# A change to a kernel

A Trainium2 kernel in raw Bass. Each change is traced through the code before it is run; then its result is given, and at the end why.

## The inputs

From the reference program:

~~~python
kernel_name = 'mk_prb_d1_jaxref_r8_d2275f'
_drawn_inputs = setup_inputs
def setup_inputs(seed: int=0):
    np.random.seed(seed)
    _w = jnp.asarray
    def _L0_attn_setup():
        import jax, jax.numpy as jnp
        import numpy as np
        B, S, E, H = (2, 256, 128, 8)
        DH = E // H
        F = DH // 2
        key = jax.random.key(seed)
        ks = jax.random.split(key, 7)
        sc = E ** (-0.5)
        return {'x': jax.random.normal(ks[0], (B, S, E), dtype=jnp.float32), 'Wq': jax.random.normal(ks[1], (E, E), dtype=jnp.float32) * sc, 'Wk': jax.random.normal(ks[2], (E, E), dtype=jnp.float32) * sc, 'Wv': jax.random.normal(ks[3], (E, E), dtype=jnp.float32) * sc, 'norm_w': jnp.ones((H, DH), dtype=jnp.float32), 'Wo': jax.random.normal(ks[4], (E, E), dtype=jnp.float32) * sc, 'bo': jnp.zeros((E,), dtype=jnp.float32), 'diff_weight': jnp.float32(0.2)}
    _L0_attn_in = _L0_attn_setup()
    def _L0_ffn_setup():
        import jax, jax.numpy as jnp
        import numpy as np
        D_MODEL, FF_DIM = (128, 256)
        N_SHARED, N_ROUTED, TOP_K = (1, 8, 2)
        BATCH, SEQ = (2, 256)
        key = jax.random.key(seed)
        ks = jax.random.split(key, 8)
        init = lambda k, shape: jax.random.normal(k, shape, jnp.float32) * 0.02
        x = jax.random.normal(ks[0], (BATCH, SEQ, D_MODEL), jnp.float32)
        Wg = init(ks[1], (D_MODEL, N_ROUTED))
        Ws1 = init(ks[2], (D_MODEL, FF_DIM))
        Ws3 = init(ks[3], (D_MODEL, FF_DIM))
        Ws2 = init(ks[4], (FF_DIM, D_MODEL))
        We1 = init(ks[5], (N_ROUTED, D_MODEL, FF_DIM))
        We3 = init(ks[6], (N_ROUTED, D_MODEL, FF_DIM))
        We2 = init(ks[7], (N_ROUTED, FF_DIM, D_MODEL))
        return {'x': x, 'Wg': Wg, 'Ws1': Ws1, 'Ws3': Ws3, 'Ws2': Ws2, 'We1': We1, 'We3': We3, 'We2': We2}
    _L0_ffn_in = _L0_ffn_setup()
    _d = {'L0_attn_x': _L0_attn_in['x'], 'L0_attn_Wq': _L0_attn_in['Wq'], 'L0_attn_Wk': _L0_attn_in['Wk'], 'L0_attn_Wv': _L0_attn_in['Wv'], 'L0_attn_norm_w': _L0_attn_in['norm_w'], 'L0_attn_Wo': _L0_attn_in['Wo'], 'L0_attn_bo': _L0_attn_in['bo'], 'L0_attn_diff_weight': _L0_attn_in['diff_weight'], 'L0_ffn_Wg': _L0_ffn_in['Wg'], 'L0_ffn_Ws1': _L0_ffn_in['Ws1'], 'L0_ffn_Ws3': _L0_ffn_in['Ws3'], 'L0_ffn_Ws2': _L0_ffn_in['Ws2'], 'L0_ffn_We1': _L0_ffn_in['We1'], 'L0_ffn_We3': _L0_ffn_in['We3'], 'L0_ffn_We2': _L0_ffn_in['We2']}
    _x0 = _d['L0_attn_x']
    _d['L0_attn_x'] = jax.random.normal(jax.random.fold_in(jax.random.key(seed), 1), (8, 512, 128), dtype=_x0.dtype)
    del _x0
    return _d
def setup_inputs(seed=0):
    import zlib
    import numpy as np
    out = dict(_drawn_inputs(seed))
    spreads = {'L0_attn_norm_w': (1.0, 0.2), 'L0_attn_bo': (0.0, 0.1)}
    factors = {'L0_ffn_Wg': 8.0,
     'L0_ffn_Ws1': 8.0,
     'L0_ffn_Ws3': 8.0,
     'L0_ffn_Ws2': 8.0,
     'L0_ffn_We1': 8.0,
     'L0_ffn_We3': 8.0,
     'L0_ffn_We2': 8.0}
    for name, (base, spread) in spreads.items():
        noise = np.random.default_rng([zlib.crc32(name.encode()), seed]).standard_normal(out[name].shape)
        drawn = base * np.exp(spread * noise) if base else spread * noise
        out[name] = jnp.asarray(drawn.astype(out[name].dtype))
    for name, factor in factors.items():
        out[name] = (out[name] * factor).astype(out[name].dtype)
    return out
~~~

## The kernel

This version passes the check below. Parts that the changes do not touch are left out, as marked.

~~~python
import concourse.bass as bass
from concourse import mybir
from contextlib import ExitStack
def differential_attention_moe_block(
    nc: bass.Bass,
    x_in: bass.AP,
    wqkv: bass.AP,
    wo: bass.AP,
    norm_w: bass.AP,
    bo: bass.AP,
    diff_weight: bass.AP,
    wgate: bass.AP,
    wexp: bass.AP,
    out: bass.AP,
):
    f32 = mybir.dt.float32
    f32r = mybir.dt.float32r
    bf16 = mybir.dt.bfloat16
    i32 = mybir.dt.int32
    ALU = mybir.AluOpType
    ACT = mybir.ActivationFunctionType
    AX = mybir.AxisListType.X
    BATCH, SEQ, D = x_in.shape
    P = 128
    H, DH, MAPS = 8, 16, 2
    FD = DH // MAPS
    HM = H * MAPS
    E = wgate.shape[1]
    FF = 256
    FC = FF // P
    TOPK, SHARED = 2, 1
    QT = SEQ // P
    NT = BATCH * QT
    PARTS, BAND, BANDS = 2, 32, 4
    STEP = PARTS * PARTS
    COLS = HM // BANDS
    HC = COLS // 2
    GROUPS = HM // 4
    QUADS = GROUPS * QT
    SLOTS = BATCH * QUADS
    SCALE = float(FD) ** -0.5
    LN_EPS, RMS_EPS = 1e-5, 2.0 ** -23
    VW, NP = 32, 12
    TOK = 256
    SH_TILES = BATCH * SEQ // TOK
    PIECES = BATCH * SEQ * TOPK // P + E
    RT_TILES = PIECES * P // TOK
    TILES = SH_TILES + RT_TILES
    ROWS = RT_TILES * TOK
    CMAX = BATCH * SEQ // P
    NW = 3
    POST = 7
    LEAD = 11
    RT_AT = [38 + 2 * r for r in range(RT_TILES)]
    SH_AT = [0, 2] + list(range(8, 36, 2))
    TILE_AT = sorted(SH_AT + RT_AT)
    LOAD_Y0 = RT_AT[-1] + 5
    COMBINE_AT = [SLOTS - LEAD + b for b in range(BATCH)]
    NORM_AT = [None, None] + [x - 13 for x in range(2, BATCH)]
    Z_AT = [-7, -3]
    PREFIX_AT = 4
    SCAT0 = 9
    FILLS, FILL_ROWS, FILL_EARLY = 12, 6, 6
    RING4 = 4 * (SLOTS - LEAD)
    W = D + 1
    NX = 4
    q_places, k_places = ((0, 1), (2, 3)), ((0, 2), (1, 3))
    TOKENS = BATCH * SEQ
    xs = nc.dram_tensor("xs", (ROWS, W), f32, kind="Internal").ap()
    yt = nc.dram_tensor("yt", (TOPK * TOKENS + P, D), f32, kind="Internal").ap()
    def tile_at(slot):
        return TILE_AT.index(slot) if slot in TILE_AT else None
    def routed(j):
        return RT_AT.index(TILE_AT[j]) if j is not None and TILE_AT[j] in RT_AT else None
    def shared(j):
        return SH_AT.index(TILE_AT[j]) if j is not None and TILE_AT[j] in SH_AT else None
    def tile_of(r):
        return TILE_AT.index(RT_AT[r])
    def weigh_at(slot):
        even = slot + 2 - slot % 2
        if slot % 2 == 0 or even >= SLOTS or tile_at(even) is not None:
            return even, 1
        return (even, 3) if even % 4 == 0 else (even + 1, 1)
    def rest(slot):
        return 3 if slot >= 0 and slot % 2 == 0 else 1
    def norm_at(slot):
        return NORM_AT.index(slot) if slot in NORM_AT else None
    ctx = ExitStack()
    with ctx:
        def sb(name, shape, dt=f32):
            return ctx.enter_context(nc.sbuf_tensor(name, shape, dt))
        def pb(name):
            return ctx.enter_context(nc.psum_tensor(name, [P, SEQ], f32))
        def sem(name):
            return ctx.enter_context(nc.semaphore(name))
        ident = sb("ident", [P, P])
        ident_b = sb("ident_b", [P, P], bf16)
# ... lines 98 to 113 left out
        xn = sb("xn", [P, NT, W])
# ... lines 115 to 144 left out
        def scratch(at, blocks):
            return wrt_all[:, at * NT * E:(at + blocks) * NT * E].rearrange("p (i e) -> p i e", e=E)
# ... lines 147 to 163 left out
        def y_rows(b):
            if b < BATCH // 2:
                at = TOPK * SEQ * b
                flat = xn[:, :, :].rearrange("p i d -> p (i d)")[:, at:at + TOPK * SEQ]
                return flat.rearrange("p (k t d) -> p k t d", k=TOPK, d=D)
            op = (qop[0] if b < BATCH - 2 else kop[0])[:, b % 2 * TOPK:b % 2 * TOPK + TOPK, :]
            return op.bitcast(f32).rearrange("p k (t d) -> p k t d", d=D)
        gbuf = [y_rows(b) for b in range(BATCH)]
        S = [pb(f"S{i}") for i in range(2)]
        ST = [pb(f"ST{i}") for i in range(2)]
        O = pb("O")
        F = [pb(f"F{i}") for i in range(3)]
        def st_bank(n):
            return ST[n % 2] if n < RING4 or n % 4 < 2 else S[n % 2]
        def s_bank(n):
            return S[n % 2] if n >= 4 * LEAD else (S[0], S[1], ST[0], ST[1], O)[n % 5]
        s_x = [sem(f"x_loaded{b}") for b in range(BATCH)]
        s_wqkv, s_small, s_wsh = sem("wqkv_loaded"), sem("small_loaded"), sem("wsh_loaded")
        s_id, s_idb, s_const, s_half, s_wo = sem("ident_set"), sem("ident_b_set"), sem("const_steps"), sem("half_set"), sem("wo_scaled")
        s_ones, s_v0, s_tri = sem("ones_set"), sem("v_set"), sem("tri_set")
        s_pz, s_fill, s_rset = sem("zero_rows_set"), sem("xs_filled"), sem("route_consts")
        s_ln, s_rstd, s_nb, s_xn, s_bias = sem("ln_steps"), sem("rstd_ready"), sem("nbias_ready"), sem("xn_ready"), sem("bias_added")
        s_xT, s_xTc, s_z, s_eg = sem("xT_ready"), sem("xT_copied"), sem("z_ready"), sem("gate_exp")
        s_wg0, s_zc, s_zt = sem("wg_zeroed"), sem("z_copied"), sem("z_turned")
        s_rt, s_pre, s_pc, s_sc = sem("route_steps"), sem("prefix_ready"), sem("prefix_copied"), sem("xs_scattered")
        s_q, s_k, s_v = sem("q_ready"), sem("k_ready"), sem("v_ready")
        s_q1, s_k1, s_qr, s_kr, s_vc = sem("q_hi"), sem("k_hi"), sem("q_lo"), sem("k_lo"), sem("v_copied")
        s_qf, s_kf = sem("q_full"), sem("k_full")
        s_lay = [sem("op_half0"), sem("op_half1")]
        s_s, s_mx, s_ms, s_mT, s_mc = sem("s_ready"), sem("max_done"), sem("max_parts"), sem("mT_ready"), sem("m_copied")
        s_ml = [sem("m_rows0"), sem("m_rows1")]
        s_st, s_p, s_av, s_oe = sem("st_ready"), sem("probs_ready"), sem("av_done"), sem("O_copied")
        s_ot, s_oc, s_inv, s_un = sem("oT_ready"), sem("o_all_ready"), sem("o_inv_ready"), sem("unpack_steps")
        s_ss, s_rms, s_nT, s_nc, s_pj, s_pd = sem("ss_steps"), sem("rms_ready"), sem("nT_ready"), sem("nT_copied"), sem("proj_ready"), sem("proj_added")
        s_wl = [sem(f"w_loaded{i}") for i in range(NW)]
        s_xl = [sem(f"xs_loaded{i}") for i in range(NX)]
        s_xt, s_xtc = sem("xsT_ready"), sem("xsT_copied")
        s_h1, s_h3, s_th, s_u, s_hid = sem("h1_ready"), sem("h3_ready"), sem("tanh_ready"), sem("u_ready"), sem("hid_ready")
        s_y, s_ysh, s_yc = sem("y_ready"), sem("shared_added"), sem("y_copied")
        s_ids = sem("row_ids_set")
        s_ys = [sem(f"y_scattered{i}") for i in range(2)]
        s_g = [sem(f"gathered{b}") for b in range(BATCH)]
        s_cmb, s_out = sem("combine_steps"), sem("out_stored")
        block = ctx.enter_context(nc.Block())
        LN_A = 9
        R_HOT, R_IDX, R_LOAD, R_STEPS = 14, 33, 36, 41
        R_DVE = {n: n for n in range(14)} | {19: 24, 20: 25} | {n: n + 3 for n in range(29, 41)}
        R_POOL = {n: 4 if n < 19 else 6 for n in (14, 15, 16, 17, 18, 21, 22, 23, 24, 25, 26, 27, 28)}
        def lay_part(engine, par, hf, src, parts, op, a, places):
            for r in places[a]:
                engine.dma_start(op[par][r::STEP, HC * hf:HC * hf + HC, :].bitcast(f32),
                                 parts[src, a, :].bitcast(f32)).then_inc(s_lay[hf], 16)
        @block.sync
        def _(sp):
            def load_x(b):
                sp.dma_start(base[:, QT * b:QT * b + QT, :], x_in[b].rearrange("(t p) d -> p t d", p=P)).then_inc(s_x[b], 16)
            def lay_q(b, hf):
                src = slice(64 * hf, 64 * hf + 64)
                sp.wait_ge(s_q1, b + 1)
                lay_part(sp, b % 2, hf, src, qparts, qop, 0, q_places)
                sp.wait_ge(s_qr, b + 1)
                lay_part(sp, b % 2, hf, src, qparts, qop, 1, q_places)
            def lay_k(b, hf):
                src = slice(64 * hf, 64 * hf + 64)
                sp.wait_ge(s_k1, b + 1)
                lay_part(sp, b % 2, hf, src, kparts, kop, 0, k_places)
                sp.wait_ge(s_kr, b + 1)
                lay_part(sp, b % 2, hf, src, kparts, kop, 1, k_places)
            def lay_half(b, hf):
                lay_q(b, hf)
                lay_k(b, hf)
            def lay_m(n):
                hf = n % 2
                sp.wait_ge(s_mc, n + 1)
                if n >= 2:
                    sp.wait_ge(s_st, 32 * (n - 1))
                for a in range(PARTS):
                    src = a * BANDS * HC
                    sp.dma_start(mop[a::BAND, HC * hf:HC * hf + HC, :].bitcast(f32),
                                 mrows[n % 2][src:src + BANDS * HC, :]).then_inc(s_ml[hf], 16)
            def load_tile(r):
                if r == 0:
                    sp.wait_ge(s_rt, R_LOAD)
                if r >= NW:
                    sp.wait_ge(s_y, tile_of(r - NW) + 1)
                for i in range(2):
                    e = sp.value_load(jidx[0:1, 2 * r + i:2 * r + i + 1], min_val=0, max_val=E - 1)
                    sp.dma_start(wrt[2 * (r % NW) + i][:, :], wexp[bass.ds(e, 1), :, :].rearrange("e p f -> (e p) f")).then_inc(s_wl[r % NW], 16)
                if r == 0:
                    sp.wait_ge(s_sc, 16 * TOPK * NT)
                if r >= NX:
                    sp.wait_ge(s_ys[1], 16 * (r - NX + 1))
                sp.dma_start(xst[r % NX][:, :, :], xs[TOK * r:TOK * r + TOK, :].rearrange("(s p) d -> p s d", p=P)).then_inc(s_xl[r % NX], 16)
            def load_y(b):
                if b == 0:
                    sp.wait_ge(s_ys[1], 16 * RT_TILES)
                if b == BATCH // 2:
                    sp.wait_ge(s_s, 4 * QUADS * (BATCH - 1))
                    sp.wait_ge(s_st, 4 * QUADS * (BATCH - 1))
                for k in range(TOPK):
                    at = TOKENS * k + SEQ * b
                    sp.dma_start(gbuf[b][:, k, :, :], yt[at:at + SEQ, :].rearrange("(t p) d -> p t d", p=P)).then_inc(s_g[b], 16)
            def store_out(n):
                sp.wait_ge(s_cmb, 8 * (n + 1))
                sp.dma_start(out[n].rearrange("(t p) d -> p t d", p=P), base[:, QT * n:QT * n + QT, :]).then_inc(s_out, 16)
            def store_last(h):
                n, t0 = BATCH - 1, 2 * h
                sp.wait_ge(s_pd, QT * n + t0 + 2)
                sp.dma_start(out[n, P * t0:P * t0 + 2 * P].rearrange("(t p) d -> p t d", p=P),
                             base[:, QT * n + t0:QT * n + t0 + 2, :]).then_inc(s_out, 16)
            def fill(n):
                sp.dma_start(xs.rearrange("(p n r) d -> n p r d", p=P, n=FILLS)[n],
                             xst[0][:, 0:1, :].to_broadcast([P, FILL_ROWS, W])).then_inc(s_fill, 16)
# ... lines 277 to 297 left out
            for slot in range(-LEAD, SLOTS + POST):
# ... lines 299 to 310 left out
                    lay_m(2 * b + 1)
                if s == 15 and 0 <= b + 1 < BATCH:
                    lay_m(2 * (b + 1))
                if 0 <= slot < FILLS - FILL_EARLY:
                    sp.wait_ge(s_st, 4 * slot + 1)
                    fill(FILL_EARLY + slot)
                r = routed(tile_at(slot + 3))
                if r is not None:
                    load_tile(r)
                if LOAD_Y0 <= slot < LOAD_Y0 + BATCH:
                    load_y(slot - LOAD_Y0)
                if slot - 1 in COMBINE_AT[:-1]:
                    store_out(COMBINE_AT.index(slot - 1))
            for h in range(2):
                store_last(h)
            sp.wait_ge(s_out, 16 * (BATCH + 1))
        def over(col, width):
            return col.unsqueeze(2).to_broadcast([col.shape[0], col.shape[1], width])
        @block.gpsimd
        def _(gp):
            G = nc.gpsimd
            G.memset(half[:, :], -0.5).then_inc(s_half, 1)
            G.memset(ident[:, :], 0.0).then_inc(s_id, 1)
            G.memset(ident_b[:, :], 0.0).then_inc(s_idb, 1)
            gp.wait_ge(s_id, 1)
            G.affine_select(out=ident[:, :], in_=ident[:, :], compare_op=ALU.not_equal, fill=1.0, base=0,
                            pattern=[[-1, P]], channel_multiplier=1).then_inc(s_id, 1)
            gp.wait_ge(s_idb, 1)
            G.affine_select(out=ident_b[:, :], in_=ident_b[:, :], compare_op=ALU.not_equal, fill=1.0, base=0,
                            pattern=[[-1, P]], channel_multiplier=1).then_inc(s_idb, 1)
            gp.wait_ge(s_half, 1)
            def ln_pow(b0, b1):
                gp.wait_ge(s_ln, LN_A * b1)
                at = slice(QT * b0, QT * b1)
                G.tensor_tensor(rstd[:, at], ve[:, at], half[:, 0:1].to_broadcast([P, QT * (b1 - b0)]), ALU.pow).then_inc(s_rstd, 1)
            def constants():
                gp.wait_ge(s_small, 16 * 5)
                G.tensor_scalar(omd[:, :], dw_col[:, :], -1.0, 1.0, ALU.mult, ALU.add).then_inc(s_const, 1)
                G.tensor_scalar(ndw[:, :], dw_col[:, :], -1.0, None, ALU.mult).then_inc(s_const, 1)
                gp.wait_ge(s_const, 2)
                G.tensor_tensor(wos[:, :], nw_col[:, :], omd[:, :], ALU.mult).then_inc(s_const, 1)
                G.tensor_scalar(bo_row[:, :], bo_row[:, :], omd[:, 0:1], None, ALU.mult).then_inc(s_const, 1)
                gp.wait_ge(s_const, 4)
                G.tensor_scalar(woT[:, :], woT[:, :], wos[:, 0:1], None, ALU.mult).then_inc(s_wo, 1)
            def add_bias(b):
                gp.wait_ge(s_xn, QT * (b + 1))
                rows = base[:, QT * b:QT * b + QT, :]
                G.tensor_tensor(rows, rows, bo_row[:, :].unsqueeze(1).to_broadcast([P, QT, D]), ALU.add).then_inc(s_bias, 1)
# ... lines 359 to 371 left out
                    gp.wait_ge(s_ss, (QT + 1) * (b - 1))
                both = o_sc[n % 2][:, :, :, :].rearrange("p t (h i) e -> p t h i e", i=MAPS)
                G.tensor_tensor(o_n[b % 2][:, :, 2 * DH * g:2 * DH * (g + 1)].rearrange("p t (h e) -> p t h e", h=2),
                                both[:, :, :, 0, :], both[:, :, :, 1, :], ALU.add).then_inc(s_un, 1)
            def rms_pow(b):
                gp.wait_ge(s_ss, (QT + 1) * (b + 1))
                G.tensor_tensor(o_ss[:, 2, :], o_ss[:, 1, :], half[:, :], ALU.pow).then_inc(s_rms, 1)
            def row_ids(k):
                if k:
                    gp.wait_ge(s_sc, 16 * NT * k)
                G.iota(xn[:, :, D:W].bitcast(i32), pattern=[[P, NT], [0, 1]], base=TOKENS * k, channel_multiplier=1).then_inc(s_ids, 1)
            def scatter(n):
                k, i = n // NT, n % NT
                if n == 0:
                    gp.wait_ge(s_fill, 16 * FILLS)
                    gp.wait_ge(s_rt, R_IDX)
                    gp.wait_ge(s_xn, NT)
                if i == 0:
                    row_ids(k)
                    gp.wait_ge(s_ids, k + 2)
                G.indirect_dma_start(xs[:, :], bass.IndirectOffsetOnAxis(ap=slot_i[:, k, i:i + 1], axis=0),
                                     xn[:, i, :], None).then_inc(s_sc, 16)
            def scatter_y(r, i):
                if i == 0:
                    gp.wait_ge(s_yc, r + 1)
                    gp.wait_ge(s_xl[r % NX], 16 * (r // NX + 1))
                    if r:
                        gp.wait_ge(s_ys[1], 16 * r)
                else:
                    gp.wait_ge(s_ys[0], 16 * (r + 1))
                G.indirect_dma_start(yt[:, :], bass.IndirectOffsetOnAxis(ap=xst[r % NX][:, i, D:W].bitcast(i32), axis=0),
                                     ysb[r % 2][:, i, :], None).then_inc(s_ys[i], 16)
            def route(n):
                gp.wait_ge(s_rt, n)
                if n == 14:
                    gp.wait_ge(s_pc, 1)
                if 14 <= n < 19:
                    a, c, d = scan[(n - 14) % 2], scan[(n - 13) % 2], 1 << (n - 14)
                    G.tensor_tensor(c[:, NT:2 * NT, :], a[:, NT:2 * NT, :], a[:, NT - d:2 * NT - d, :], ALU.add).then_inc(s_rt, 1)
                if 21 <= n < 24:
                    a, c, d = ecnt[(n - 21) % 2], ecnt[(n - 20) % 2], 1 << (n - 21)
                    G.tensor_tensor(c[:, E:2 * E], a[:, E:2 * E], a[:, E - d:2 * E - d], ALU.add).then_inc(s_rt, 1)
                if n == 24:
                    G.tensor_scalar(ebase[:, :], ecnt[1][:, E - 1:2 * E - 1], float(P), None, ALU.mult).then_inc(s_rt, 1)
                if n == 25:
                    G.tensor_tensor(cand[:, :, :], scan[1][:, NT - 1:2 * NT - 1, :],
                                    ebase[:, :].unsqueeze(1).to_broadcast([P, NT, E]), ALU.add).then_inc(s_rt, 1)
                if n == 26:
                    G.tensor_tensor(cand[:, :, :], pre[:, :, :], cand[:, :, :], ALU.add).then_inc(s_rt, 1)
                if n == 27:
                    G.tensor_tensor(hot1[:, :, :], hot1[:, :, :], cand[:, :, :], ALU.mult).then_inc(s_rt, 1)
                if n == 28:
                    G.tensor_tensor(hot2[:, :, :], hot2[:, :, :], cand[:, :, :], ALU.mult).then_inc(s_rt, 1)
# ... lines 425 to 438 left out
            G.memset(xst[0][:, 0, 0:D], 0.0).then_inc(s_pz, 1)
            G.iota(xst[0][:, 0, D:W].bitcast(i32), pattern=[[0, 1]], base=TOPK * TOKENS, channel_multiplier=1).then_inc(s_ids, 1)
            G.iota(step128[:, :], pattern=[[P, CMAX]], base=0, channel_multiplier=0,
                   allow_small_or_imprecise_dtypes=True).then_inc(s_rset, 1)
            G.iota(jrow[:, :], pattern=[[1, PIECES]], base=0, channel_multiplier=0,
                   allow_small_or_imprecise_dtypes=True).then_inc(s_rset, 1)
            for i in range(2):
                G.memset(scan[i][:, 0:NT, :], 0.0).then_inc(s_rset, 1)
                G.memset(ecnt[i][:, 0:E], 0.0).then_inc(s_rset, 1)
            constants()
# ... lines 449 to 452 left out
            for slot in range(-LEAD, SLOTS + POST):
                b, s = slot // QUADS, slot % QUADS
                x = slot + LEAD - 2
                if 0 <= x < BATCH:
                    add_bias(x)
                if s == 2 and 1 <= b < BATCH:
                    unpack(b - 1, 3)
                if s == (5 if b < BATCH else 3) and 1 <= b:
                    rms_pow(b - 1)
                if s in (6, 10, 14) and 0 <= b < BATCH:
                    unpack(b, (s - 6) // 4)
                for n in range(R_STEPS):
                    if R_POOL.get(n) == slot:
                        route(n)
                if slot >= SCAT0:
                    for i in range(2 + slot % 2):
                        if scat < TOPK * NT:
                            gp.wait_ge(s_mx, 4 * (slot + LEAD) + 1 + i)
                            scatter(scat)
                            scat += 1
                for i in (1, 0):
                    r = routed(tile_at(slot - 3 - i))
                    if r is not None:
                        scatter_y(r, i)
        @block.scalar
        def _(act):
            A = nc.scalar.activation
            def normalise(b):
                act.wait_ge(s_nb, b + 1 if b < 2 else b // 2 + 2)
                for i in range(QT * b, QT * b + QT):
                    A(xn[:, i, 0:D], base[:, i, :], ACT.Identity, bias=nbias[:, i:i + 1], scale=rstd[:, i:i + 1]).then_inc(s_xn, 1)
            def copy_xT(b):
                act.wait_ge(s_xT, b + 1)
                A(xT[:, b, :], (ST[1] if b == 1 else F[0])[:, :], ACT.Copy).then_inc(s_xTc, 1)
# ... lines 487 to 495 left out
            def copy_k(b):
                act.wait_ge(s_k, b + 1)
                if b >= 1:
                    act.wait_ge(s_lay[0], 16 * 8 * b)
                    act.wait_ge(s_lay[1], 16 * 8 * b)
                A(kparts[:, 0, :], F[2][:, :], ACT.Copy).then_inc(s_k1, 1)
                if b >= 1:
                    A(kparts[:, 1, :].bitcast(f32), F[2][:, :], ACT.Copy).then_inc(s_kf, 1)
            def copy_v(b):
                act.wait_ge(s_v, b + 1)
                if b == 0:
                    act.wait_ge(s_v0, 4)
                A(vop[b % 2][:, :, :, 0:DH], F[0 if b == 0 else 2][:, :].rearrange("p (t h e) -> p t h e", t=QT, h=H), ACT.Copy).then_inc(s_vc, 1)
            def copy_m(n):
                act.wait_ge(s_mT, n + 1)
                if n >= 2:
                    act.wait_ge(s_ml[n % 2], 32 * (n // 2))
                A(mrows[n % 2][:, :], F[2][0:PARTS * BANDS * HC, :], ACT.Copy).then_inc(s_mc, 1)
            def copy_O(b, g):
                n = GROUPS * b + g
                act.wait_ge(s_av, QT * (n + 1))
                if n >= 2:
                    act.wait_ge(s_ot, n - 1)
                A(oT[n % 2][:, :], O[:, :], ACT.Copy).then_inc(s_oe, 1)
            def copy_o(b, g):
                n = GROUPS * b + g
                act.wait_ge(s_ot, n + 1)
                if n >= 2:
                    act.wait_ge(s_un, 3 * (n - 2) + 2)
                A(o_all[n % 2][:, :, :, :], F[2][:, :].rearrange("p (t j c) -> p t j c", t=QT, j=4)[:, :, :, 0:DH + 1],
                  ACT.Copy).then_inc(s_oc, 1)
            def copy_nT(b):
                act.wait_ge(s_nT, b + 1)
                if b >= 1:
                    act.wait_ge(s_pj, b)
                A(nT[:, :], F[2][:, :], ACT.Copy).then_inc(s_nc, 1)
            def copy_xsT(r):
                act.wait_ge(s_xt, r + 1)
                if r >= 2:
                    act.wait_ge(s_h3, tile_of(r - 2) + 1)
                A(xsT[r % 2][:, :], F[0][:, 0:TOK], ACT.Copy).then_inc(s_xtc, 1)
            def tanh_half(j):
                act.wait_ge(s_h1, j + 1)
                if j >= 2:
                    act.wait_ge(s_y, j - 1)
                A(hid[j % 2][:, :, :].rearrange("p c t -> p (c t)"), F[0][:, :], ACT.Tanh, scale=0.5).then_inc(s_th, 1)
            def copy_y(r):
                act.wait_ge(s_y, tile_of(r) + 1)
                if r >= 2:
                    act.wait_ge(s_ys[1], 16 * (r - 1))
                A(ysb[r % 2][:, :, :].rearrange("p s d -> p (s d)"), F[2][:, 0:TOK], ACT.Copy).then_inc(s_yc, 1)
            def exp_tile(slot, k):
                n = 4 * slot + k
                act.wait_ge(s_st, n + 1)
                if n >= NP:
                    act.wait_ge(s_av, slot - 2)
                A(probs[:, n % NP, :], st_bank(n)[:, :], ACT.Exp, scale=SCALE).then_inc(s_p, 1)
            def copy_z(g):
                act.wait_ge(s_z, g + 1)
                if g:
                    act.wait_ge(s_zt, g)
                A(nT[:, :], F[1][:, :], ACT.Copy).then_inc(s_zc, 1)
            def gate_exp(g):
                act.wait_ge(s_zt, g + 1)
                rows = eg[:, NT // 2 * g:NT // 2 * (g + 1), :].rearrange("p (j t) e -> p j t e", t=QT)
                A(rows, F[1][:, :].rearrange("p (t j e) -> p j t e", t=QT, j=4)[:, :, :, 0:E], ACT.Exp, scale=-1.0).then_inc(s_eg, 1)
            def copy_prefix():
                act.wait_ge(s_pre, 1)
                act.wait_ge(s_rset, 6)
                A(wrt_all[:, 7 * NT * E:9 * NT * E], F[0][:, :], ACT.Copy).then_inc(s_pc, 1)
            normalise(0)
            copy_xT(0)
# ... lines 568 to 624 left out
        def _(dve):
            V = nc.vector
# ... lines 627 to 635 left out
            def ln_bias(n, b0, b1):
                dve.wait_ge(s_rstd, n)
                at = slice(QT * b0, QT * b1)
                V.scalar_tensor_tensor(out=nbias[:, at], in0=mv[:, at, 0], scalar=-1.0, in1=rstd[:, at],
                                       op0=ALU.mult, op1=ALU.mult).then_inc(s_nb, 1)
            def residue_q(b):
                dve.wait_ge(s_q1, b + 1)
                if b >= 1:
                    dve.wait_ge(s_qf, b)
                full = F[1][:, :] if b == 0 else qparts[:, 1, :].bitcast(f32)
                V.tensor_tensor(qparts[:, 1, :], full, qparts[:, 0, :].bitcast(f32), ALU.subtract).then_inc(s_qr, 1)
            def residue_k(b):
                dve.wait_ge(s_k1, b + 1)
                if b >= 1:
                    dve.wait_ge(s_kf, b)
                full = F[2][:, :] if b == 0 else kparts[:, 1, :].bitcast(f32)
                V.tensor_tensor(kparts[:, 1, :], full, kparts[:, 0, :].bitcast(f32), ALU.subtract).then_inc(s_kr, 1)
            def route(n):
# ... lines 654 to 667 left out
                if n in (4, 10):
                    V.tensor_tensor(cand[:, :, :], cand[:, :, :], rank[:, :].unsqueeze(1).to_broadcast([P, NT, E]), ALU.mult).then_inc(s_rt, 1)
                if n == 6:
                    V.tensor_tensor(hot1[:, :, :], cand[:, :, :], over(rank1, E), ALU.is_equal).then_inc(s_rt, 1)
# ... lines 672 to 688 left out
                if n == 37:
                    V.tensor_scalar(total, total, 2.0 * (SHARED + TOPK), None, ALU.mult).then_inc(s_rt, 1)
                if n == 38:
                    V.reciprocal(inv, total).then_inc(s_rt, 1)
# ... lines 693 to 716 left out
            def row_max(slot, k):
                n = 4 * slot + k
                q, hf = slot % QUADS, slot // 8 % 2
                dve.wait_ge(s_s, n + 1)
                if slot % 8 == 0 and k == 0 and slot >= 16:
                    dve.wait_ge(s_ms, 3 * (slot // 8 - 1))
                V.reduce_max(rowmax[hf][:, (k + 2) % BANDS, q // QT % HC, q % QT:q % QT + 1], s_bank(n)[:, :], AX).then_inc(s_mx, 1)
            def max_parts(n, i):
                hf = n % 2
                m = rowmax[hf][:, :, :, :].rearrange("p j c t -> p t j c")
                if i == 0:
                    dve.wait_ge(s_mx, 32 * (n + 1))
                    if n >= 2:
                        dve.wait_ge(s_mT, n - 1)
# ... lines 731 to 737 left out
            def gate_u(j):
                dve.wait_ge(s_th, j + 1)
                V.scalar_tensor_tensor(out=hid[j % 2][:, :, :].rearrange("p c t -> p (c t)"),
                                       in0=hid[j % 2][:, :, :].rearrange("p c t -> p (c t)"), scalar=1.0, in1=F[0][:, :],
                                       op0=ALU.add, op1=ALU.mult).then_inc(s_u, 1)
            def gate_hid(j):
                dve.wait_ge(s_u, j + 1)
                dve.wait_ge(s_h3, j + 1)
                V.tensor_tensor(hid[j % 2][:, :, :].rearrange("p c t -> p (c t)"), F[1][:, :],
                                hid[j % 2][:, :, :].rearrange("p c t -> p (c t)"), ALU.mult).then_inc(s_hid, 1)
            def add_shared(j, i):
                dve.wait_ge(s_y, j + 1)
                dve.wait_ge(s_bias, i // 2 + 1)
                rows = base[:, 2 * i:2 * i + 2, :].rearrange("p s d -> p (s d)")
                V.scalar_tensor_tensor(out=rows, in0=F[2][:, 0:TOK], scalar=0.5 / (SHARED + TOPK), in1=rows,
                                       op0=ALU.mult, op1=ALU.add).then_inc(s_ysh, 1)
            def inverse(b, g):
                n = GROUPS * b + g
                dve.wait_ge(s_oc, n + 1)
                if n >= 2:
                    dve.wait_ge(s_un, 3 * (n - 2) + 2)
                V.reciprocal(o_inv[n % 2][:, :, :], o_all[n % 2][:, :, :, DH]).then_inc(s_inv, 1)
# ... lines 760 to 773 left out
            def squares(b):
                dve.wait_ge(s_un, 3 * GROUPS * (b + 1))
                if b >= 1:
                    dve.wait_ge(s_rms, b)
                for t in range(QT):
                    if b or t:
                        dve.wait_ge(s_ss, (QT + 1) * b + t)
                    V.tensor_tensor_reduce(out=sq[:, :], in0=o_n[b % 2][:, t, :], in1=o_n[b % 2][:, t, :], scale=1.0, scalar=0.0,
                                           op0=ALU.mult, op1=ALU.add, accum_out=o_ss[:, 0, t:t + 1]).then_inc(s_ss, 1)
                dve.wait_ge(s_ss, (QT + 1) * b + QT)
                V.tensor_scalar(o_ss[:, 1, :], o_ss[:, 0, :], 1.0 / D, RMS_EPS, ALU.mult, ALU.add).then_inc(s_ss, 1)
            def add_proj(b):
                dve.wait_ge(s_pj, b + 1)
                dve.wait_ge(s_rms, b + 1)
                dve.wait_ge(s_ysh, 2 * (b + 1))
                if b == BATCH - 1:
                    dve.wait_ge(s_cmb, 8 * (b + 1))
                for t in range(QT):
                    row = base[:, QT * b + t, :]
                    V.scalar_tensor_tensor(out=row, in0=F[1][:, t * P:(t + 1) * P], scalar=o_ss[:, 2, t:t + 1], in1=row,
                                           op0=ALU.mult, op1=ALU.add).then_inc(s_pd, 1)
            def combine(b):
                dve.wait_ge(s_g[b], 16 * TOPK)
                dve.wait_ge(s_rt, R_STEPS)
                dve.wait_ge(s_ysh, 2 * (b + 1))
                if b < BATCH - 1:
                    dve.wait_ge(s_pd, QT * (b + 1))
                for k in range(TOPK):
                    for t in range(QT):
                        if k:
                            dve.wait_ge(s_cmb, 8 * b + t + 1)
                        row = base[:, QT * b + t, :]
                        V.scalar_tensor_tensor(out=row, in0=gbuf[b][:, k, t, :], scalar=wts[:, k, QT * b + t:QT * b + t + 1],
                                               in1=row, op0=ALU.mult, op1=ALU.add).then_inc(s_cmb, 1)
# ... lines 808 to 823 left out
            for slot in range(-LEAD, SLOTS + POST):
# ... lines 825 to 832 left out
                for k in range(4):
# ... lines 834 to 845 left out
                    if k == 1:
                        if s == 4 and 1 <= b < BATCH:
                            squares(b - 1)
                        if s == 8 and 1 <= b < BATCH:
                            add_proj(b - 1)
                        if slot == -LEAD:
                            ln_bias(5, 6, 8)
                        if slot == -8:
# ... lines 854 to 859 left out
                    if k == 3:
                        if s == 1 and b >= 1:
                            inverse(b - 1, 3)
                        if s == 1 and b == BATCH:
                            unpack_last()
                        if s in (5, 9, 13) and 0 <= b < BATCH:
                            inverse(b, (s - 5) // 4)
                        if s == 2 and b == BATCH:
                            squares(b - 1)
                        if s == 4 and b == BATCH:
                            add_proj(b - 1)
                        if slot in COMBINE_AT:
                            combine(COMBINE_AT.index(slot))
        @block.tensor
        def _(pe):
            mm, tr = nc.tensor.matmul, nc.tensor.transpose
            free = [None, None, None]
            END = SLOTS + 1
            def claim(f, s_done, value):
                if free[f] is not None:
                    pe.wait_ge(*free[f])
                free[f] = (s_done, value)
                return F[f]
            def keep_busy(n):
                for _ in range(n):
                    mm(O[:, 0:P], ident_b[:, :], ident_b[:, :], start=True, stop=True)
            def do_xT(b):
                bank = ST[1] if b == 1 else claim(0, s_xTc, b + 1)
                pe.wait_ge(s_xn, QT * (b + 1))
                for t in range(QT):
                    last = tr(bank[:, t * P:(t + 1) * P], xn[:, QT * b + t, 0:D], ident[:, :])
                last.then_inc(s_xT, 1)
            def do_q(b):
                bank = claim(1, s_qr, 1) if b == 0 else claim(1 if b == 1 else 2, s_qf, b)
                pe.wait_ge(s_xTc, b + 1)
                mm(bank[:, :], wqkvT[:, 0, :], xT[:, b, :], start=True, stop=True).then_inc(s_q, 1)
            def do_k(b):
                bank = claim(2, s_kr, 1) if b == 0 else claim(2, s_kf, b)
                mm(bank[:, :], wqkvT[:, 1, :], xT[:, b, :], start=True, stop=True).then_inc(s_k, 1)
            def do_v(b):
                bank = claim(0 if b == 0 else 2, s_vc, b + 1)
                for t in range(QT):
                    last = mm(bank[:, t * P:(t + 1) * P], xT[:, b, t * P:(t + 1) * P], wqkvT[:, 2, :], start=True, stop=True)
                last.then_inc(s_v, 1)
            def do_z(g):
                bank = claim(1, s_zc, g + 1)
                pe.wait_ge(s_xTc, 4 * (g + 1))
                for j in range(4):
                    last = mm(bank[VW * j:VW * (j + 1), :], wg[:, :], xT[:, 4 * g + j, :], start=True, stop=True, tile_position=(0, VW * j))
                last.then_inc(s_z, 1)
            def turn_z(g):
                bank = claim(1, s_eg, g + 1)
                pe.wait_ge(s_zc, g + 1)
                for t in range(QT):
                    last = tr(bank[:, t * P:(t + 1) * P], nT[:, t * P:(t + 1) * P], ident[:, :])
                last.then_inc(s_zt, 1)
            def do_prefix():
                bank = claim(0, s_pc, 1)
                pe.wait_ge(s_tri, 3)
                pe.wait_ge(s_rt, R_HOT)
                h = hot[:, :, :].rearrange("p i e -> p (i e)")
                mm(bank[:, 0:NT * E], ones_w[:, :], h, start=True, stop=True)
                mm(bank[:, NT * E:2 * NT * E], tri[:, :], h, start=True, stop=True).then_inc(s_pre, 1)
            def do_mT(n):
                bank = claim(2, s_mc, n + 1)
                pe.wait_ge(s_ms, 3 * n + 3)
                for t in range(QT):
                    last = tr(bank[0:PARTS * BANDS * HC, t * P:(t + 1) * P],
                              mparts[n % 2][:, t, :, :, :].rearrange("p a j c -> p (a j c)").bitcast(f32), ident[:, :])
                last.then_inc(s_mT, 1)
            def do_oT(b, g):
                n = GROUPS * b + g
                bank = claim(2, s_oc, n + 1)
                pe.wait_ge(s_oe, n + 1)
                for t in range(QT):
                    last = tr(bank[:, t * P:(t + 1) * P], oT[n % 2][:, t * P:(t + 1) * P], ident[:, :])
                last.then_inc(s_ot, 1)
            def do_nT(b):
                bank = claim(2, s_nc, b + 1)
                pe.wait_ge(s_un, 3 * GROUPS * (b + 1))
                for t in range(QT):
                    last = tr(bank[:, t * P:(t + 1) * P], o_n[b % 2][:, t, :], ident[:, :])
                last.then_inc(s_nT, 1)
            def do_proj(b):
                bank = claim(1, s_pd, QT * (b + 1))
                if b == 0:
                    pe.wait_ge(s_wo, 1)
                pe.wait_ge(s_nc, b + 1)
                for t in range(QT):
                    last = mm(bank[:, t * P:(t + 1) * P], nT[:, t * P:(t + 1) * P], woT[:, :], start=True, stop=True)
                last.then_inc(s_pj, 1)
            def score_max(slot, k):
                n = 4 * slot + k
                b, q, hf = slot // QUADS, slot % QUADS, slot // 8 % 2
                if slot % 8 == 0 and k == 0:
                    pe.wait_ge(s_lay[hf], 16 * 8 * (b + 1))
                if n >= 4 * LEAD + 2:
                    pe.wait_ge(s_mx, n - 1)
                elif n >= 4 * LEAD:
                    pe.wait_ge(s_mx, n - 3)
                elif n >= 5:
                    pe.wait_ge(s_mx, n - 4)
                c, t, at = q // QT, q % QT, (k + 2) % BANDS * BAND
                mm(s_bank(n)[:, :], qop[b % 2][at:at + BAND, c, t * P:(t + 1) * P], kop[b % 2][at:at + BAND, c, :],
                   start=True, stop=True, tile_position=(at, 0)).then_inc(s_s, 1)
            def score_exp(slot, k):
                n = 4 * slot + k
# ... lines 967 to 973 left out
                elif n >= RING4 + 2:
                    pe.wait_ge(s_mx, 4 * SLOTS)
                elif n >= 2:
                    pe.wait_ge(s_p, n - 1)
                else:
                    pe.wait_ge(s_mx, 4 * LEAD - 1 + n)
                c, t, at = q // QT, q % QT, k * BAND
                mm(st_bank(n)[:, :], kop[b % 2][at:at + BAND, c, t * P:(t + 1) * P], qop[b % 2][at:at + BAND, c, :],
                   start=True, stop=False, tile_position=(at, 0))
            def subtract_max(slot, k):
                n, c, at = 4 * slot + k, slot % QUADS // QT, k * BAND
                mm(st_bank(n)[:, :], ones_r[at:at + PARTS, :], mop[at:at + PARTS, c, :],
                   start=False, stop=True, tile_position=(at, 0)).then_inc(s_st, 1)
            def weigh(slot):
                b, g, t = slot // QUADS, slot % QUADS // QT, slot % QT
                if t == 0 and g == 0:
                    pe.wait_ge(s_vc, b + 1)
                if t == 0 and slot:
                    pe.wait_ge(s_oe, slot // QT)
                for j in range(4):
                    n = 4 * slot + j
                    pe.wait_ge(s_p, n + 1)
                    last = mm(O[VW * j:VW * (j + 1), :], vop[b % 2][:, t, (4 * g + j) // MAPS, :], probs[:, n % NP, :],
                              start=(t == 0), stop=(t == QT - 1), tile_position=(0, VW * j))
                last.then_inc(s_av, 1)
            def weights(j, i):
                r = routed(j)
                return wsh if r is None else wrt[2 * (r % NW) + i]
            def tokens(j):
                r, i = routed(j), shared(j)
                if r is None:
                    return xT[:, i // 2, i % 2 * TOK:i % 2 * TOK + TOK]
                return xsT[r % 2][:, :]
            def do_xsT(r):
                bank = claim(0, s_xtc, r + 1)
                pe.wait_ge(s_xl[r % NX], 16 * (r // NX + 1))
                for i in range(2):
                    last = tr(bank[:, i * P:(i + 1) * P], xst[r % NX][:, i, 0:D], ident[:, :])
                last.then_inc(s_xt, 1)
# ... lines 1013 to 1044 left out
            def other(slot):
                b, s = slot // QUADS, slot % QUADS
                if s == 1 and b >= 1:
                    do_oT(b - 1, 3)
                if s == 3 and b >= 1:
                    do_nT(b - 1)
                if s in (5, 9, 13) and 0 <= b < BATCH:
                    do_oT(b, (s - 5) // 4)
                if s == 6 and 0 <= b < BATCH:
                    do_mT(2 * b + 1)
                if s == 14 and 0 <= b + 1 < BATCH:
                    do_mT(2 * (b + 1))
                if s == 8 and 2 <= b + 2 < BATCH:
                    do_q(b + 2)
                if s == 10 and 2 <= b + 2 < BATCH:
                    do_k(b + 2)
                if s == 12 and 1 <= b + 1 < BATCH:
                    do_v(b + 1)
            pe.wait_ge(s_idb, 2)
            keep_busy(115)
            pe.wait_ge(s_id, 2)
            do_xT(0)
            pe.wait_ge(s_wqkv, 16)
            do_q(0)
            do_k(0)
            do_xT(1)
            do_q(1)
            do_k(1)
            do_v(0)
            pe.wait_ge(s_small, 16 * 5)
            for slot in range(-LEAD, SLOTS + POST):
                b, s = slot // QUADS, slot % QUADS
                for k in range(4):
                    if slot < 0 and k == 0:
                        for i in range(4):
                            score_max(slot + LEAD, i)
                    if slot >= 0 and k % 2 == 1:
                        for i in (k - 1, k):
                            if slot < SLOTS:
                                score_exp(slot, i)
                        for i in (k - 1, k):
                            if slot + LEAD < SLOTS:
                                score_max(slot + LEAD, i)
                        for i in (k - 1, k):
                            if slot < SLOTS:
                                subtract_max(slot, i)
                    for i in (slot - 2, slot - 1):
                        if 0 <= i < SLOTS and weigh_at(i) == (slot, k):
                            weigh(i)
                    if k == 1:
                        if s == (8 if b < BATCH else 4) and b >= 1:
                            do_proj(b - 1)
                        if slot == PREFIX_AT:
                            do_prefix()
                    j = tile_at(slot)
                    if j is not None and k == 3:
                        up(j, 0)
                    j = tile_at(slot - 1)
                    if j is not None and k == 1:
                        up(j, 1)
                    if k == rest(slot):
                        x = norm_at(slot - 2)
                        if x is not None:
                            do_xT(x)
                        other(slot)
                        if slot == END:
                            keep_busy(28)
                        if slot == END + 2:
                            keep_busy(10)
                    if k == 3:
                        if slot in Z_AT:
                            do_z(Z_AT.index(slot))
                        if slot - 1 in Z_AT:
                            turn_z(Z_AT.index(slot - 1))
                        r = routed(tile_at(slot + 1))
                        if r is not None:
                            do_xsT(r)
                        j = tile_at(slot - 1)
                        if j is not None:
                            down(j)
def kernel(**inputs):
    import numpy as np
    import concourse.bacc as bacc
    from concourse.bass_utils import run_bass_kernel_spmd
# ... lines 1129 to 1146 left out
    for name, value in laid.items():
        a = np.ascontiguousarray(value)
        arrays[f"in_{name}"] = a
        args.append(nc.dram_tensor(f"in_{name}", a.shape, mybir.dt.from_np(a.dtype), kind="ExternalInput").ap())
    args.append(nc.dram_tensor("out_x", x.shape, mybir.dt.float32, kind="ExternalOutput").ap())
# ... lines 1152 to 1155 left out
~~~

## The check

Each version is built for the chip and then run in the instruction-level simulator with its race detector on. The run must end, and the outputs must be finite and agree with the reference within bounds. A version can fail by a data race, a semaphore race, a deadlock, NaN or inf, wrong values, a read of memory that it has not written, or a refusal by the build. The simulator fills memory that was never written with NaN and refuses most reads of bytes that still belong to an earlier tile.

## Change 1, to the kernel above

~~~diff
--- before.py
+++ after.py
@@ -51,11 +51,11 @@
     NW = 3
     POST = 7
     LEAD = 11
-    RT_AT = [38 + 2 * r for r in range(RT_TILES)]
-    SH_AT = [0, 2] + list(range(8, 36, 2))
+    RT_AT = [44 + 2 * r for r in range(RT_TILES)]
+    SH_AT = [0, 2, 8, 10, 12, 14, 18, 20, 24, 26, 30, 34, 38, 116, 120, 124]
     TILE_AT = sorted(SH_AT + RT_AT)
     LOAD_Y0 = RT_AT[-1] + 5
-    COMBINE_AT = [SLOTS - LEAD + b for b in range(BATCH)]
+    COMBINE_AT = [LOAD_Y0 + 2 + b for b in range(BATCH - 1)] + [SLOTS - 1]
     NORM_AT = [None, None] + [x - 13 for x in range(2, BATCH)]
     Z_AT = [-7, -3]
     PREFIX_AT = 4
@@ -317,9 +317,10 @@
                 r = routed(tile_at(slot + 3))
                 if r is not None:
                     load_tile(r)
-                if LOAD_Y0 <= slot < LOAD_Y0 + BATCH:
-                    load_y(slot - LOAD_Y0)
-                if slot - 1 in COMBINE_AT[:-1]:
+                if LOAD_Y0 <= slot < LOAD_Y0 + BATCH // 2:
+                    load_y(2 * (slot - LOAD_Y0))
+                    load_y(2 * (slot - LOAD_Y0) + 1)
+                if slot - 1 in COMBINE_AT:
                     store_out(COMBINE_AT.index(slot - 1))
             for h in range(2):
                 store_last(h)
@@ -389,6 +390,8 @@
                 if i == 0:
                     row_ids(k)
                     gp.wait_ge(s_ids, k + 2)
+                if n >= 2:
+                    gp.wait_ge(s_sc, 16 * (n - 1))
                 G.indirect_dma_start(xs[:, :], bass.IndirectOffsetOnAxis(ap=slot_i[:, k, i:i + 1], axis=0),
                                      xn[:, i, :], None).then_inc(s_sc, 16)
             def scatter_y(r, i):
@@ -465,9 +468,9 @@
                     if R_POOL.get(n) == slot:
                         route(n)
                 if slot >= SCAT0:
-                    for i in range(2 + slot % 2):
+                    for i in range(2):
                         if scat < TOPK * NT:
-                            gp.wait_ge(s_mx, 4 * (slot + LEAD) + 1 + i)
+                            gp.wait_ge(s_mx, 4 * (slot + LEAD) + 1 + 2 * i)
                             scatter(scat)
                             scat += 1
                 for i in (1, 0):
@@ -868,8 +871,9 @@
                             squares(b - 1)
                         if s == 4 and b == BATCH:
                             add_proj(b - 1)
-                        if slot in COMBINE_AT:
-                            combine(COMBINE_AT.index(slot))
+                        for i in range(BATCH):
+                            if COMBINE_AT[i] == slot:
+                                combine(i)
         @block.tensor
         def _(pe):
             mm, tr = nc.tensor.matmul, nc.tensor.transpose
@@ -880,9 +884,11 @@
                     pe.wait_ge(*free[f])
                 free[f] = (s_done, value)
                 return F[f]
-            def keep_busy(n):
+            def keep_busy(n, f=None):
+                if f is not None and free[f] is not None:
+                    pe.wait_ge(*free[f])
                 for _ in range(n):
-                    mm(O[:, 0:P], ident_b[:, :], ident_b[:, :], start=True, stop=True)
+                    mm((O if f is None else F[f])[:, 0:P], ident_b[:, :], ident_b[:, :], start=True, stop=True)
             def do_xT(b):
                 bank = ST[1] if b == 1 else claim(0, s_xTc, b + 1)
                 pe.wait_ge(s_xn, QT * (b + 1))
@@ -1072,12 +1078,15 @@
             do_k(1)
             do_v(0)
             pe.wait_ge(s_small, 16 * 5)
+            keep_busy(40)
             for slot in range(-LEAD, SLOTS + POST):
                 b, s = slot // QUADS, slot % QUADS
                 for k in range(4):
                     if slot < 0 and k == 0:
                         for i in range(4):
                             score_max(slot + LEAD, i)
+                        if -LEAD <= slot < -2:
+                            keep_busy(8, 2)
                     if slot >= 0 and k % 2 == 1:
                         for i in (k - 1, k):
                             if slot < SLOTS:
@@ -1088,6 +1097,8 @@
                         for i in (k - 1, k):
                             if slot < SLOTS:
                                 subtract_max(slot, i)
+                    if k == 1 and RT_AT[-1] < slot < SLOTS and slot % 4 in (2, 3):
+                        keep_busy(6, 0)
                     for i in (slot - 2, slot - 1):
                         if 0 <= i < SLOTS and weigh_at(i) == (slot, k):
                             weigh(i)
@@ -1107,6 +1118,10 @@
                         if x is not None:
                             do_xT(x)
                         other(slot)
+                        if -LEAD + 2 < slot < -1:
+                            keep_busy(8, 2)
+                        if slot == -1:
+                            keep_busy(28, 2)
                         if slot == END:
                             keep_busy(28)
                         if slot == END + 2:
@@ -1116,6 +1131,10 @@
                             do_z(Z_AT.index(slot))
                         if slot - 1 in Z_AT:
                             turn_z(Z_AT.index(slot - 1))
+                        if RT_AT[-1] < slot < SLOTS and slot % 4 in (2, 3):
+                            keep_busy(6, 0)
+                        if -LEAD <= slot < -2:
+                            keep_busy(8, 2)
                         r = routed(tile_at(slot + 1))
                         if r is not None:
                             do_xsT(r)
~~~

### Trace

1. Hunks in order.
 - RT_AT starts at 44, SH_AT becomes a list, and COMBINE_AT and LOAD_Y0 move.
 - SP loads two batches of yt rows per slot and tests all of COMBINE_AT for stores.
 - `scatter` gains a wait on s_sc.
 - The scatter rate becomes two per slot, with s_mx thresholds +1 and +3.
 - The DVE combine loop runs over every index.
 - `keep_busy` gains a bank argument f (O, or F[f] after waiting on free[f]).
 - New calls: 40 matmuls on O, groups of 8 or 28 on F[2] at negative slots, and groups of 6 on F[0] late.

2. Constants. BATCH=8, QT=4, NT=32, QUADS=16, SLOTS=128. With E=8, PIECES=64+8=72, RT_TILES=36 and SH_TILES=16. RT_AT=44..114 in steps of 2. SH_AT has 16 entries, all even and disjoint from RT_AT. LOAD_Y0=119. COMBINE_AT=[121..127]+[127], which is 8 entries.

3. Do the late shared tiles starve `add_proj` or `combine`? add_proj(5) at slot 104 needs s_ysh 12, and 13 shared tiles are placed by slot 38. add_proj(6) at 120 needs 14, and tile 13 is at 116. combine(7) at 127 needs 16, and tile 15 is at 124 with `down` at 125. combine(6) needs s_pd 28, given by add_proj(6) at 120. The exact DVE position of `add_shared` is not printed, but the spacing leaves room. The counts agree.

4. Stores. SP slot 122 gives store_out(0) and slot 127 gives store_out(5). At slot 128, `COMBINE_AT.index(127)` returns 6, so store_out(6) runs. Index 7 is never returned, and `store_last` writes batch 7 in two parts. That is 7+2=9 DMAs, and the closing wait is 16*(BATCH+1)=144. Exact.

5. Does combine(7) in the same slot as combine(6) disturb s_cmb? The loop runs 6 and then 7, giving 56 and then 64. add_proj(7) waits 8*8=64. Both follow program order on DVE.

6. load_y. Slot 119 loads 0 and 1, 120 loads 2 and 3, 121 loads 4 and 5, and 122 loads 6 and 7. Batch 0 waits `s_ys[1]` at 576, and the last scatter_y(35,1) is issued at Pool slot 114+4=118. Batches 0 to 3 overwrite xn, whose scatters SP has already awaited through `sp.wait_ge(s_sc, 16 * TOPK * NT)`. Batch 4 waits s_s and s_st at 448, so batch 6 no longer reads qop[0] or kop[0]. The overwritten bytes are free.

7. Scatter rate. 64 scatters at two per slot from slot 9 end at slot 40. load_tile(0) runs on SP at slot 41. It waits s_sc 1024, the total of all scatters, so no partial count is involved there. Thresholds on s_mx reach 4*(40+11)+3=207, well inside what row_max produces.

8. The added line is `if n >= 2: gp.wait_ge(s_sc, 16 * (n - 1))`, before an `indirect_dma_start(...).then_inc(s_sc, 16)`.
 First trips: n=0 issues without this wait and n=1 does the same. Neither completion has been awaited. At n=2 the wait is for 16 while scatters 0 and 1 can both be in flight, with up to 32 increments outstanding.
 Question: which increments make up the 16?
 The Trainium skill's DMA page states that each SDMA engine posts its own +1 independently. With two DMAs sharing a semaphore, the later one's early completions can fill the count before the earlier one has landed. So 16 can be scatter 0's sixteen, or a mixture with scatter 1's.

9. Does another line order scatter 1 after scatter 0? Between them Pool only waits on s_mx (81, then 83), which DVE increments. Neither speaks of s_sc. Issue order on the Pool queue is not completion order, so nothing closes it.
 Middle trip: n=20 waits 304 = 16*19. Scatters 0..19 are issued, and the previous wait, at n=19, was for 288. Scatters 18 and 19 may both be open, and an earlier one too if it was overtaken. The ambiguity recurs.
 At n=32, `row_ids(1)` waits 512, all that was issued, so the count is exact again. At n=33 the wait is 512, already met. n=34 waits 528 with 32 and 33 in flight, which is ambiguous again. Last trip: n=63 waits 992 with 1008 possible.

10. Is such a partial wait present anywhere in the printed passing code?
 - s_fill is awaited at 192, its full total.
 - s_g[b] is awaited at 32, full.
 - `s_lay` is awaited at whole-batch totals, with copy_k holding back the next batch's `lay_k` until they arrive.
 - `scatter_y` lets only one DMA per s_ys semaphore fly, since scatter_y(r,0) waits s_ys[1] at 16r.
 - s_xl is split into four semaphores.
 The old scatter had no wait inside a group. The new one is the only wait that a different mix of increments can satisfy. Data is not harmed by it: the rows of xs are distinct and row_ids still waits for all. The fault is in the semaphore itself.

11. keep_busy(40) on O comes before the loop. The first reader of O is row_max for n=4, whose matmul is issued at slot -10, later on the PE queue. The operands ident_b are ready by `pe.wait_ge(s_idb, 2)`. Legal.

12. keep_busy(8,2) at slot -11 waits free[2]=(s_kf,1) from do_k(1). Could that hang? copy_k(1) needs s_lay of both halves at 128, while the earlier code first waited on s_kf at do_mT(0) in slot -2. ACT's position for copy_k(1) is in left-out lines, so this stays open. At slot -2 the call follows do_mT(0) and waits s_mc 1, and copy_m(0)'s place on ACT is likewise left out. Memory is safe: free[2] covers the last reader and PE writes are in order.

13. keep_busy(6,0) fires at 115, 118, 119, 122, 123, 126 and 127. Slot 115, k=1 is the tightest: it waits for F[0] of the tile started at 114, k=3. The claim line of `up` and the DVE position of gate_u are left out. No accumulation group is open in F[0] once its reader is done, so the clearing matmuls harm nothing. No hang follows from printed lines.

14. weigh_at adapts to tile_at. Slot 3 still goes to (4,3), and slot 21 goes to (23,1) because 22 has no tile. exp_tile(24) needs weigh(21), done at 23. Order is kept.

15. Weighing. The only fault that follows from printed lines is the wait at n=2, met at Pool slot 10 (slot 9 issues scatters 0 and 1), which increments of either scatter can satisfy. It is there on every schedule as a property of the program. The early s_kf and s_mc waits are unresolved hang risks and rank lower. The forecast is a semaphore race on s_sc.

Verdict before the run: it fails with a semaphore race (chance of passing: 14 in 100).

### Result

The version failed with a semaphore race.

~~~text
SemaphoreRace: Pool (I-1625) waits for semaphore $137 xs_scattered >= 16, which can be met by Pool (I-1611) (incremented it to 16) and also by Pool (I-1615) (incremented it to 32): on hardware the wait may pass after either.
~~~

## Trying a fix

Step 8 holds: Pool's wait for `xs_scattered >= 16` is the one at n=2, and I-1611 and I-1615 are scatters 0 and 1, each adding 16. The repair must await everything issued. Waiting for `16 * n` at even n keeps pairs in flight.

~~~diff
--- before.py
+++ after.py
@@ -391,6 +391,6 @@
                     row_ids(k)
                     gp.wait_ge(s_ids, k + 2)
-                if n >= 2:
-                    gp.wait_ge(s_sc, 16 * (n - 1))
+                if n and n % 2 == 0:
+                    gp.wait_ge(s_sc, 16 * n)
                 G.indirect_dma_start(xs[:, :], bass.IndirectOffsetOnAxis(ap=slot_i[:, k, i:i + 1], axis=0),
                                      xn[:, i, :], None).then_inc(s_sc, 16)
~~~

At n=2 the count 32 needs both issued scatters, and scatters 2 and 3 are issued after the wait. The same holds up to n=62 with 992; n=32 repeats the 512 of `row_ids(1)`. The total of 1024 is unchanged. Scatters depend on nothing later, so this wait adds no cycle. The remaining risk is a hidden hang or race around the new `keep_busy` calls or the late shared tiles, whose neighbours are partly left out. Chance of passing: 77 in 100.

The patched version passed the check.

The run confirms that waiting for the total issued at each even n removes the ambiguity, and no second fault shows; it was the simulator's run, not a chip's. The patch cures the fault and gives up the overlap between pairs: for even n, scatter n+2 no longer starts while n+1 is in flight. "The repair must await everything issued" is too strong, since separate semaphores for scatters in flight together would also give exact counts.

## Why change 1 failed

The deciding rule is in the message, and the Trainium skill's DMA page gives its ground: the engines of a DMA finish independently, so a semaphore shared by two unordered DMAs can reach a count before the earlier one has landed. Before the change, the scatters had no wait inside a group, only waits for totals.

On a chip the wait could really pass early, but it only throttles issue. `row_ids(1)` still needs all 512 and `load_tile(0)` all 1024 before anything reuses or reads the data, and the earlier kernel had no such wait. The printed code shows no harm; not run.

The trace in hindsight. The forecast of the trace was right. Steps 8 and 9 decided it, and the recount agrees: the wait asks for 16 of 32 at n=2, 304 of 320 at n=20, 528 of 544 at n=34, and 992 of 1008 at n=63.

One detail of step 9 is off: Pool's `s_mx` wait for 81 stands before scatter 0, so only the wait for 83 lies between the two scatters. Its conclusion holds.

Step 10's "the only wait that a different mix of increments can satisfy" could not cover the left-out lines. Steps 12 and 13 left hang doubts that rested on unseen ACT and DVE order. The patched version keeps those `keep_busy` calls and ended its run, so the simulator meets no hang there. The `add_shared` placement in step 3 was also unseen, and its waits are met in that same run.

To carry over. When a wait is added to throttle DMAs that share one semaphore, compare its value with the increments of every DMA issued by then: a value below that total leaves increments out, and, unless increments already awaited meet it, it races when one left out is ordered neither after the wait nor after the increments that the wait counts. Check that the wait asks for the whole total, or that every DMA left out is ordered in one of those two ways, as when it was issued only after the counted ones had been awaited.
